# A change to a kernel

A Trainium2 kernel in raw Bass. Each change is traced through the code before it is run; then its result is given, and at the end why.

## The inputs

From the reference program:

~~~python
kernel_name = 'mk_xattn_seq_d1_seqx_r4_1e631f'
~~~

The reference program's inputs, by name, type and shape:

~~~text
x: float32 [32, 256, 256]
ctx_768: float32 [32, 256, 192]
L0_xattn_ln1_g: float32 [256]
L0_xattn_ln1_b: float32 [256]
L0_xattn_ln2_g: float32 [256]
L0_xattn_ln2_b: float32 [256]
L0_xattn_ln3_g: float32 [256]
L0_xattn_ln3_b: float32 [256]
L0_xattn_sa_wq: float32 [256, 1024]
L0_xattn_sa_wk: float32 [256, 1024]
L0_xattn_sa_wv: float32 [256, 1024]
L0_xattn_sa_wo: float32 [1024, 256]
L0_xattn_sa_bo: float32 [256]
L0_xattn_ca_wq: float32 [256, 1024]
L0_xattn_ca_wk: float32 [192, 1024]
L0_xattn_ca_wv: float32 [192, 1024]
L0_xattn_ca_wo: float32 [1024, 256]
L0_xattn_ca_bo: float32 [256]
L0_xattn_ff_w1: float32 [256, 2048]
L0_xattn_ff_b1: float32 [2048]
L0_xattn_ff_w2: float32 [1024, 256]
L0_xattn_ff_b2: float32 [256]
~~~

## The kernel

This version passes the check below. Parts that the changes do not touch are left out, as marked.

~~~python
from contextlib import ExitStack
from concourse import mybir
F32 = mybir.dt.float32
F32R = mybir.dt.float32r
ALU = mybir.AluOpType
ACT = mybir.ActivationFunctionType
AX_X = mybir.AxisListType.X
P = 128
D = 256
DK = D // P
S = 256
IT = S // P
H = 16
DH = 64
DA = H * DH
PAIRS = H // 2
HALF = PAIRS // 2
BEGUN = 4
WHOLE = 3
FF_WHOLE = 2
STEPS = PAIRS // 2
RING = 4
BLK = 32
NB = P // BLK
ROWS = 2 * IT
BANKS = 3
MOVES = 16 * NB * NB
STAGES = 4
EPS = 1e-5
SCALE = DH ** -0.5
DFF = 4 * D
FT = DFF // P
WCOLS = 2048
FILL, START, STEADY, LAST, DRAIN = ("nxt",), ("cur", "nxt"), ("prv", "cur", "nxt"), ("prv", "cur"), ("prv",)
LEFT, RIGHT = slice(0, DH), slice(DH, 2 * DH)
STEP_UNITS = (
    ((("v", 0, 0), "cur"), (("qk", 2), "cur"), (("qk", 3), "cur"), (("v", 0, 1), "cur")),
    ((("qk", 4), "cur"), (("qk", 5), "cur"), (("wo", 0), "prv")),
    ((("v", 1, 0), "cur"), (("x",), "nxt"), (("qk", 6), "cur"), (("qk", 7), "cur"), (("v", 1, 1), "cur")),
    ((("qk", 0), "nxt"), (("qk", 1), "nxt"), (("wo", 1), "prv")),
)
ORDER = [user for step in STEP_UNITS for user in step]
assert len(ORDER) % BANKS == 0 and len(STEP_UNITS) == STEPS
def bank_of(unit):
    return [u for u, _ in ORDER].index(unit) % BANKS
def by_tensor(b):
    return isinstance(b, int) and b < WHOLE
def user_before(t, unit, batches):
    place = [u for u, _ in ORDER].index(unit)
    if not isinstance(t, int):
        place -= BANKS
        while ORDER[place] == (("x",), "nxt"):
            place -= BANKS
        u, part = ORDER[place]
        return u, batch_of(t - 1 if place < 0 else t, part)
    while t >= -1:
        place -= BANKS
        if place < 0:
            place, t = place + len(ORDER), t - 1
        u, part = ORDER[place]
        if t >= -1 and 0 <= batch_of(t, part) < batches and (u != ("x",) or by_tensor(batch_of(t, part))):
            return u, batch_of(t, part)
    return None
def attended(t, n, parts):
    part, step = ("prv", n + 2) if n < 2 else ("cur", n - 2)
    return (batch_of(t, part), step) if part in parts else None
def attended_before(t, n, parts):
    if n:
        return attended(t, n - 1, parts)
    return (t - 1, 1) if "prv" in parts else None
def moved(t, n, parts):
    if n:
        return (t, n - 1) if "cur" in parts else None
    return (t - 1, STEPS - 1) if "prv" in parts else None
def two_steps_before(b, n):
    return (b, n - 2) if n >= 2 else (b - 1, n + 2)
def batch_of(t, part):
    return t - 1 if part == "prv" else t if part == "cur" else t + 1
def at_least(eng, sem, value):
    if not (isinstance(value, int) and value <= 0):
        eng.wait_ge(sem, value)
def over_batches(eng, batches, iteration):
    iteration(0, START, 0)
    with eng.Fori(1, batches - 4, 2) as t:
        for i in range(2):
            iteration(t + i if i else t, STEADY, (1 + i) % 2)
    for t in (batches - 3, batches - 2):
        iteration(t, STEADY, t % 2)
    iteration(batches - 1, LAST, 1)
    iteration(batches, DRAIN, 0)
PIECES = (("qk", 0), ("v", 0), ("qk", 2), ("qk", 4), ("v", 1), ("qk", 6), ("wo", 0), ("wo", 1))
def columns(piece):
    kind, i = piece
    if kind == "qk":
        return (0, 1), slice(i * P, (i + 2) * P)
    if kind == "v":
        return (2,), slice(i * HALF * P, (i + 1) * HALF * P)
    return (3,), None
def columns_of(w, piece, slot):
    _, cols = columns(piece)
    if cols is None:
        return w[:, slot, piece[1] * DA:(piece[1] + 1) * DA]
    return w[:, slot, :].rearrange("p (k n) -> p k n", k=DK)[:, :, cols]
def block_kernel(nc, x, ctx, ln1_g, ln1_b, ln2_g, ln2_b, ln3_g, ln3_b, sa_wq, sa_wk, sa_wv, sa_wo, sa_bo,
                 ca_wq, ca_wk, ca_wv, ca_wo, ca_bo, ff_w1, ff_b1, ff_w2, ff_b2, out):
    B = x.shape[0]
    DC = ca_wk.shape[0]
    stack = ExitStack()
    with stack:
        def sb(name, shape, dt=F32):
            return stack.enter_context(nc.sbuf_tensor(name, shape, dt))
        def psum(name, shape):
            return stack.enter_context(nc.psum_tensor(name, shape, F32))
        def sem(name):
            return stack.enter_context(nc.semaphore(name))
        x_sa = nc.dram_tensor("x_sa_dram", (B, S, D), F32).ap()
        x_ca = nc.dram_tensor("x_ca_dram", (B, S, D), F32).ap()
        rows_t = nc.dram_tensor("rows_t_dram", (DK, P, S), F32).ap()
        s_ps = psum("s_ps", [P, 2, 2, IT * S])
        unit_ps = psum("unit_ps", [P, BANKS, 2 * S])
        o_ps = psum("o_ps", [P, 2, S])
        w_hi = sb("w_hi", [P, 4, WCOLS], F32R)
        w_lo = sb("w_lo", [P, 4, WCOLS], F32R)
        w_stage = sb("w_stage", [P, STAGES, WCOLS])
        ln_gain = sb("ln_gain", [P, 3, DK])
        ln_bias = sb("ln_bias", [P, 3, DK])
        b1_col = sb("b1_col", [P, 2 * FT])
        out_bias = sb("out_bias", [P, 3, D])
        ident = sb("ident", [P, P])
        neg_half = sb("neg_half", [P, IT])
        eps = sb("eps", [P, IT])
        x_ln = sb("x_ln", [P, IT, D])
        x_n = sb("x_n", [P, IT, D])
        ctx_in = sb("ctx_in", [P, DK, S])
        x_res = sb("x_res", [P, IT, D])
        x_rb = sb("x_rb", [P, IT, D])
        x_out = sb("x_out", [P, IT, D])
# ... lines 138 to 162 left out
        PARAMS = 16 * 8
# ... lines 164 to 166 left out
        param_ld = sem("param_ld")
        piece_ld = [sem(f"piece_ld{i}") for i in range(len(PIECES))]
        ca_ld = sem("ca_ld")
        ff_ld = [sem(f"ff_ld{i}") for i in range(3)]
        w_hi_done = sem("w_hi_done")
        w_lo_done = sem("w_lo_done")
        ff_hi_done = sem("ff_hi_done")
        ff_lo_done = sem("ff_lo_done")
        ff_w2_lo = sem("ff_w2_lo")
        class NormSemaphores:
            def __init__(self, name):
                self.x_ld = sem(f"{name}_x_ld")
                self.res_ld = sem(f"{name}_res_ld")
                self.stored = sem(f"{name}_stored")
                self.bn_done = sem(f"{name}_bn_done")
                self.stats_done = sem(f"{name}_stats_done")
                self.eps_done = sem(f"{name}_eps_done")
                self.rstd_ready = sem(f"{name}_rstd_ready")
                self.ln_done = sem(f"{name}_ln_done")
                self.x_full = sem(f"{name}_x_full")
                self.row_blocks = sem(f"{name}_row_blocks")
                self.rows_st = sem(f"{name}_rows_st")
                self.rows_ld = sem(f"{name}_rows_ld")
                self.x_hi = sem(f"{name}_x_hi")
                self.x_lo = sem(f"{name}_x_lo")
                self.xrb_done = sem(f"{name}_xrb_done")
        class Pass:
            def __init__(self, name, norm, x_in, x_to, has_ctx, weights, first, by_act):
                self.by_act = by_act
                self.norm, self.x_in, self.x_to, self.has_ctx, self.first = norm, x_in, x_to, has_ctx, first
                self.weights = weights
                self.kv = 1 if has_ctx else 0
                self.pieces_before = first // B * len(PIECES)
                self.pt_ld = [sem(f"{name}_pt_ld{i}") for i in range(2)]
        class Attention(NormSemaphores):
            def __init__(self, name):
                super().__init__(name)
                self.ctx_ld = sem(f"{name}_ctx_ld")
                self.ctx_hi = sem(f"{name}_ctx_hi")
                self.ctx_lo = sem(f"{name}_ctx_lo")
                self.h_done = sem(f"{name}_h_done")
                self.qk_full = sem(f"{name}_qk_full")
                self.qk_hi = sem(f"{name}_qk_hi")
                self.qk_lo = sem(f"{name}_qk_lo")
                self.v_full = sem(f"{name}_v_full")
                self.v_done = sem(f"{name}_v_done")
                self.s_full = sem(f"{name}_s_full")
                self.max_done = sem(f"{name}_max_done")
                self.exp_done = sem(f"{name}_exp_done")
                self.inv_done = sem(f"{name}_inv_done")
                self.norm_done = sem(f"{name}_norm_done")
                self.blocks_done = sem(f"{name}_blocks_done")
                self.o_full = sem(f"{name}_o_full")
                self.a_hi_done = sem(f"{name}_a_hi_done")
                self.a_lo_done = sem(f"{name}_a_lo_done")
                self.wo_full = sem(f"{name}_wo_full")
                self.wo_done = sem(f"{name}_wo_done")
            def bank_free(self, eng, t, unit):
                user = user_before(t, unit, 2 * B)
                if user:
                    (kind, *rest), b = user
                    if kind == "qk":
                        at_least(eng, self.qk_lo, b * PAIRS + rest[0] + 1)
                    elif kind == "v":
                        at_least(eng, self.v_done, b * 4 + 2 * rest[0] + rest[1] + 1)
                    elif kind == "wo":
                        at_least(eng, self.wo_done, b * 2 + rest[0] + 1)
                    else:
                        at_least(eng, self.h_done, b + 1)
        class FeedForwardPass(NormSemaphores):
            def __init__(self, name, norm, x_in):
                super().__init__(name)
                self.norm, self.x_in = norm, x_in
                self.h_done = sem(f"{name}_h_done")
                self.p_full = sem(f"{name}_p_full")
                self.gate_done = sem(f"{name}_gate_done")
                self.hid_done = sem(f"{name}_hid_done")
                self.u_hi = sem(f"{name}_u_hi")
                self.u_lo = sem(f"{name}_u_lo")
                self.w2_full = sem(f"{name}_w2_full")
                self.y_done = sem(f"{name}_y_done")
        sa = Pass("sa", 0, x, x_sa, False, (sa_wq, sa_wk, sa_wv, sa_wo), 0, 3)
        ca = Pass("ca", 1, x_sa, x_ca, True, (ca_wq, ca_wk, ca_wv, ca_wo), B, 4)
        at = Attention("at")
        ff = FeedForwardPass("ff", 2, x_ca)
        SCALES = (SCALE, 1.0, 1.0, 1.0)
        TOTAL = 2 * B
        def pass_of(b, home):
            return home if not isinstance(b, int) else sa if b < B else ca
        def over_attention(eng, iteration):
            iteration(-1, FILL, sa)
            iteration(0, START, sa)
            iteration(1, STEADY, sa)
            with eng.Fori(2, B - 2, 1) as t:
                iteration(t, STEADY, sa)
            for t in (B - 2, B - 1, B, B + 1):
                iteration(t, STEADY, sa if t < B else ca)
            with eng.Fori(B + 2, TOTAL - 2, 1) as t:
                iteration(t, STEADY, ca)
            iteration(TOTAL - 2, STEADY, ca)
            iteration(TOTAL - 1, LAST, ca)
            iteration(TOTAL, DRAIN, ca)
        def landed(b, n, home):
            ph = pass_of(b, home)
            return ph.pt_ld[n % 2], MOVES * (2 * (b - ph.first) + n // 2 + 1)
        w1_v = ff_w1.rearrange("(k p) n -> p k n", p=P)
        ff_weights = (w1_v[:, 0, :], w1_v[:, 1, :], ff_w2.rearrange("(k p) n -> p k n", p=P))
        assert DC - P == P // 2
        def hi_first(t, n):
            return {(-1, 0): [0], (-1, 3): [2], (0, 0): [3]}.get((t, n), []) if isinstance(t, int) else []
        def placed(t, n, own, second):
            if not isinstance(t, int):
                return []
            return own.get((t, n), []) + [len(PIECES) + i for i in second.get((t - B, n), [])]
        def hi_last(t, n):
            return placed(t, n, {(-1, 1): [1], (0, 0): [4, 5], (0, 1): [6], (0, 2): [7]},
                          {(-1, 0): [0], (-1, 1): [1, 2], (-1, 2): [3], (-1, 3): [4], (0, 0): [5], (0, 2): [6], (1, 0): [7]})
        def lo_first(t, n):
            return placed(t, n, {(-1, 1): [0], (-1, 3): [1, 2], (0, 0): [3], (0, 1): [4]}, {})
        def lo_last(t, n):
            return placed(t, n, {(0, 1): [5], (0, 2): [6], (0, 3): [7]},
                          {(-1, 1): [0], (-1, 2): [1, 2], (-1, 3): [3], (0, 0): [4], (0, 1): [5], (0, 3): [6], (1, 1): [7]})
        def by_blocks(t, parts):
            return parts in (STEADY,) and "nxt" in parts
        def rows_ahead(t, parts):
            return parts in (START, STEADY) and not (isinstance(t, int) and t + 2 >= B)
        def norms(t, parts, home):
            if parts == FILL:
                return [(at, sa, 0, 0)]
            if parts == START:
                return [(at, sa, 1, 0), (at, sa, 2, 2)]
            if parts == LAST:
                return [(ff, ff, 0, 0)]
            return [] if isinstance(t, int) and t + 2 >= TOTAL else [(at, pass_of(t + 2, home), t + 2, 0)]
        def blocks_ahead(t, parts):
            return parts == STEADY and not (isinstance(t, int) and t + 2 >= TOTAL)
        def blocks_next(t, parts):
            return "nxt" in parts and not by_tensor(t + 1)
        def shuffled(rows):
            return rows.rearrange("p (k c j) -> p k j c", c=BLK, j=NB)
        def straight(rows):
            return rows.rearrange("p (k j c) -> p k j c", c=BLK, j=NB)
        def tiles(a):
            return a.rearrange("(i p) d -> p i d", p=P)
        def f32(a):
            return a.bitcast(F32)
        def load_norm(eng, i, g, b, done):
            eng.dma_start(ln_gain[:, i, :], g.rearrange("(k p) -> p k", p=P), allow_slow_non_contiguous=True).then_inc(done, 16)
            eng.dma_start(ln_bias[:, i, :], b.rearrange("(k p) -> p k", p=P), allow_slow_non_contiguous=True).then_inc(done, 16)
        block = stack.enter_context(nc.Block())
        @block.sync
        def _(sp):
            def load_piece(i):
                for slot in columns(PIECES[i])[0]:
                    w = sa.weights[slot].rearrange("(k p) n -> p k n", p=P)
                    _, cols = columns(PIECES[i])
                    if cols is None:
                        half = PIECES[i][1]
                        sp.dma_start(columns_of(w_stage, PIECES[i], slot).rearrange("p (k n) -> p k n", k=HALF),
                                     w[:, half * HALF:(half + 1) * HALF, :]).then_inc(piece_ld[i], 16)
                    else:
                        sp.dma_start(columns_of(w_stage, PIECES[i], slot), w[:, :, cols]).then_inc(piece_ld[i], 16)
            def load_cross_weight(slot):
                w = ca.weights[slot]
                sp.wait_ge(w_lo_done, len(PIECES))
                if w.shape[0] == DC:
                    last = slice(DA, 2 * DA)
# ... lines 334 to 339 left out
            def load_ff_weight(k):
                w, dst = ff_weights[k], w_stage[:, k, :]
                sp.wait_ge(w_lo_done, 2 * len(PIECES))
                if len(w.shape) == 3:
                    dst = dst.rearrange("p (k n) -> p k n", k=w.shape[1])
                sp.dma_start(dst, w).then_inc(ff_ld[k], 16)
            def in_register(value):
                return value if isinstance(value, int) else sp.to_reg(value)
            def load_rows(b, rows):
                normalised, stored = in_register(b), in_register(16 * (b + B + 1))
                sp.wait_ge(ff.ln_done, normalised)
                sp.wait_ge(at.stored, stored)
                sp.dma_start(x_ln[:], rows).then_inc(ff.x_ld, 16)
            def store_row_blocks(sems, b, whole):
                sp.wait_ge(sems.row_blocks, b - whole + 1)
                sp.dma_start(rows_t.rearrange("k p x -> p k x"),
                             row_blocks[:].rearrange("p (k j) r -> p k (j r)", k=DK)).then_inc(sems.rows_st, 16)
            def load_rows_transposed(sems, b, whole):
                stored, shifted = in_register(16 * (b - whole + 1)), in_register(b)
                sp.wait_ge(sems.rows_st, stored)
                sp.wait_ge(sems.h_done, shifted)
                sp.dma_start(rows_in[:].rearrange("p k (q r) -> p k q r", q=NB),
                             rows_t.rearrange("k (q c) (j r) -> (c j) k q r", q=NB, j=NB)).then_inc(sems.rows_ld, 16)
            def load_context(ph, b):
                at_least(sp, at.ctx_lo, 2 * (b - ph.first))
                sp.dma_start(ctx_in[:], ctx[b - ph.first].rearrange("(k p) s -> p k s", p=P)).then_inc(at.ctx_ld, 16)
            def move_blocks(b, n, home):
                freed, ready = b * STEPS + n - 1, b * PAIRS + 2 * n + 2
                if not isinstance(b, int):
                    freed, ready = sp.to_reg(freed), sp.to_reg(ready)
                at_least(sp, at.o_full, freed)
# ... lines 371 to 375 left out
            def attention_iteration(t, parts, home):
                if "nxt" in parts and (ph := pass_of(t + 1, home)).has_ctx:
                    load_context(ph, t + 1)
                if blocks_next(t, parts):
                    load_rows_transposed(at, t + 1, WHOLE)
                for n in range(STEPS):
                    if n == 3 and "prv" in parts:
                        ph = pass_of(t - 1, home)
                        sp.wait_ge(at.wo_done, 2 * t)
                        sp.dma_start(tiles(ph.x_to[t - 1 - ph.first]), x_out[:]).then_inc(at.stored, 16)
                    if n == 3 and blocks_ahead(t, parts):
                        store_row_blocks(at, t + 2, WHOLE)
                    if "cur" in parts:
                        ph = pass_of(t, home)
                        move_blocks(t, n, home)
                        if n == 1:
                            at_least(sp, at.xrb_done, t)
                            sp.dma_start(x_res[:], tiles(ph.x_in[t - ph.first])).then_inc(at.res_ld, 16)
                    if isinstance(t, int) and t == 1:
                        load_cross_weight(n)
                    for k in {(B + 1, 2): [0], (B + 1, 3): [1], (TOTAL - 1, 0): [2]}.get((t, n), []) if isinstance(t, int) else []:
                        load_ff_weight(k)
                    if parts == LAST and n == 2:
                        load_rows(1, tiles(x_ca[1]))
                    if parts == DRAIN and n == 0:
                        sp.wait_ge(at.xrb_done, TOTAL)
                        sp.dma_start(x_res[:], tiles(x_ca[0])).then_inc(ff.res_ld, 16)
            sp.dma_start(x_ln[:], tiles(x[0])).then_inc(at.x_ld, 16)
            load_piece(0)
            for i in range(1, len(PIECES)):
                load_piece(i)
            load_norm(sp, 1, ln2_g, ln2_b, param_ld)
# ... lines 408 to 430 left out
        def _(pe):
            def three(a_hi, a_lo, b_hi, b_lo):
                return [(a_hi, b_hi), (a_hi, b_lo), (a_lo, b_hi)]
            def product(dst, terms, start=True, stop=True):
                for n, (a, b) in enumerate(terms):
                    last = nc.tensor.matmul(dst, a, b, start=start and n == 0, stop=stop and n == len(terms) - 1)
                return last
            def scores(t, m):
                g = t * PAIRS + m
                r = m % RING
                if m % 2 == 0:
                    pe.wait_ge(at.qk_lo, g + 2)
                at_least(pe, at.exp_done, g - 1)
                for it in range(IT):
                    rows = slice(it * P, (it + 1) * P)
                    for n, (q, k) in enumerate(((qk_hi, qk_hi), (qk_hi, qk_lo), (qk_lo, qk_hi))):
                        for hd, part in enumerate((LEFT, RIGHT)):
                            last = nc.tensor.matmul(s_ps[:, m % 2, hd, it * S:(it + 1) * S], q[part, r, 0, rows],
                                                    k[part, r, 1, :], start=n == 0, stop=n == 2)
                last.then_inc(at.s_full, 1)
            def attend(b, n, home):
                pe.wait_ge(*landed(b, n, home))
                pe.wait_ge(at.v_done, 4 * b + (2 if n < STEPS // 2 else 4))
                at_least(pe, at.a_lo_done, b * STEPS + n)
                for i in range(2):
                    p = pT[:, n % 2, i, :, :].rearrange("p a (j h i c) -> p j h i a c", j=IT, h=2, i=IT)
                    for jt in range(IT):
                        for hd, part in enumerate((LEFT, RIGHT)):
                            last = nc.tensor.matmul(o_ps[part, i, :], v_f[:, jt, 2 * (2 * n + i) + hd, :], p[:, jt, hd],
                                                    start=jt == 0, stop=jt == IT - 1)
                last.then_inc(at.o_full, 1)
            def projection(slot, cols, side, tokens):
                terms = []
                for k in range(DK):
                    w = slice(k * DA + cols.start, k * DA + cols.stop)
                    if side == 1 and k == DK - 1:
                        terms += [(w_hi[:, slot, w], hT_hi[:, side, k, tokens]), (w_lo[:, slot, w], hT_hi[:, side, k, tokens])]
                    else:
                        terms += three(w_hi[:, slot, w], w_lo[:, slot, w], hT_hi[:, side, k, tokens], hT_lo[:, side, k, tokens])
                return terms
            def run_unit(t, home, unit, part):
                b = batch_of(t, part)
                ph = pass_of(b, home)
                first = isinstance(b, int) and b == ph.first
                bank = unit_ps[:, bank_of(unit), :]
                at.bank_free(pe, t, unit)
                if unit[0] == "qk":
                    m = unit[1]
                    if m == 0:
                        pe.wait_ge(at.x_lo, b + 1)
                        if ph.has_ctx:
                            pe.wait_ge(at.ctx_lo, 2 * (b - ph.first + 1))
                    if first and m % 2 == 0:
                        pe.wait_ge(w_lo_done, ph.pieces_before + PIECES.index(("qk", m)) + 1)
                    cols = slice(m * P, (m + 1) * P)
                    product(bank[:, 0:S], projection(0, cols, 0, slice(0, S)))
                    product(bank[:, S:2 * S], projection(1, cols, ph.kv, slice(0, S))).then_inc(at.qk_full, 1)
                elif unit[0] == "v":
                    _, c, jt = unit
                    if first and jt == 0:
                        pe.wait_ge(w_lo_done, ph.pieces_before + PIECES.index(("v", c)) + 1)
                    rows = slice(jt * P, (jt + 1) * P)
                    cols = slice(c * HALF * P, (c + 1) * HALF * P)
                    product(bank, [(h, w) for w, h in projection(2, cols, ph.kv, rows)]).then_inc(at.v_full, 1)
                elif unit[0] == "wo":
                    half = unit[1]
                    if first:
                        pe.wait_ge(w_lo_done, ph.pieces_before + PIECES.index(("wo", half)) + 1)
                    pe.wait_ge(at.a_lo_done, b * STEPS + 2 * half + 2)
                    for it in range(IT):
                        rows = slice(it * P, (it + 1) * P)
                        last = product(bank[:, it * D:(it + 1) * D],
                                       [term for m in range(half * HALF, (half + 1) * HALF)
                                        for term in three(a_hi[:, m, rows], a_lo[:, m, rows], w_hi[:, 3, m * D:(m + 1) * D],
                                                          w_lo[:, 3, m * D:(m + 1) * D])])
                    last.then_inc(at.wo_full, 1)
                else:
                    pe.wait_ge(at.ln_done, b + 1)
                    for k in range(DK):
                        for it in range(IT):
                            last = nc.tensor.transpose(bank[:, k * S + it * P:k * S + (it + 1) * P],
                                                       x_n[:, it, k * P:(k + 1) * P], ident[:])
                    last.then_inc(at.x_full, 1)
            def hidden(t, m, parity):
                g = t * FT + m
                if m == 0:
                    pe.wait_ge(ff.x_lo, t + 1)
                at_least(pe, ff.hid_done, g - 3)
                for half in range(2):
                    cols = slice(half * DFF + m * P, half * DFF + (m + 1) * P)
                    last = product(s_ps[:, m % 4 // 2, m % 2, half * S:(half + 1) * S],
                                   [term for k in range(DK) for term in three(w_hi[:, k, cols], w_lo[:, k, cols],
                                                                              hT_hi[:, parity, k, :], hT_lo[:, parity, k, :])])
                last.then_inc(ff.p_full, 1)
            def down(b, m):
                pe.wait_ge(ff.u_lo, b * FT + m + 1)
                if m == 0:
                    at_least(pe, ff.y_done, IT * b)
                for it, bank in enumerate((unit_ps[:, 0, :], unit_ps[:, 1, :])):
                    rows = slice(it * P, (it + 1) * P)
                    last = product(bank[:, 0:D], three(a_hi[:, m, rows], a_lo[:, m, rows],
                                                       w_hi[:, 2, m * D:(m + 1) * D], w_lo[:, 2, m * D:(m + 1) * D]),
                                   start=m == 0, stop=m == FT - 1)
                    if m == FT - 1:
                        last.then_inc(ff.w2_full, 1)
            def transpose_rows(b):
                pe.wait_ge(ff.ln_done, b + 1)
                for k in range(DK):
                    for it in range(IT):
                        last = nc.tensor.transpose(unit_ps[:, 2, k * S + it * P:k * S + (it + 1) * P],
                                                   x_n[:, it, k * P:(k + 1) * P], ident[:])
                last.then_inc(ff.x_full, 1)
            def end_attention():
                last = TOTAL - 1
                pe.wait_ge(at.wo_done, 2 * last)
                transpose_rows(0)
                run_unit(TOTAL, ca, ("wo", 0), "prv")
                attend(last, 2, ca)
                pe.wait_ge(ff_lo_done, 2)
                pe.wait_ge(at.exp_done, TOTAL * PAIRS)
                for m in range(BEGUN - 1):
                    hidden(0, m, 0)
                attend(last, 3, ca)
                hidden(0, BEGUN - 1, 0)
                run_unit(TOTAL, ca, ("wo", 1), "prv")
            def attention_iteration(t, parts, home):
                if parts == DRAIN:
                    end_attention()
                    return
                for n in range(STEPS):
                    if "cur" in parts:
                        scores(t, 2 * n)
                        scores(t, 2 * n + 1)
                    for unit, part in STEP_UNITS[n]:
                        if part in parts and (unit != ("x",) or by_tensor(t + 1)):
                            run_unit(t, home, unit, part)
                    if behind := attended(t, n, parts):
                        attend(*behind, home)
            pe.wait_ge(const_ready, 4)
            over_attention(pe, attention_iteration)
            def iteration(t, parts, parity):
                for m in range(FT):
                    if "cur" in parts and not (parts == START and m < BEGUN):
                        hidden(t, m, parity)
                    if m == BEGUN + 1 and parts == START:
                        pe.wait_ge(at.wo_done, 2 * TOTAL)
                        transpose_rows(1)
                    if m < 2 and "prv" in parts:
                        down(t - 1, m + FT - 2)
                    if m == BEGUN and parts == START:
                        pe.wait_ge(at.wo_done, 2 * TOTAL - 1)
                        pe.wait_ge(ff_w2_lo, 1)
                    if "cur" in parts:
                        for d in {4: (0,), 5: (1,), 6: (2, 3), 7: (4, 5)}.get(m, ()) if parts == START else (m - 2,) if m >= 2 else ():
                            down(t, d)
            over_batches(pe, B, iteration)
        @block.scalar
        def _(act):
            def split_piece(p):
                i = p % len(PIECES)
                act.wait_ge(piece_ld[i], 16 * len(columns(PIECES[i])[0]))
                if p >= len(PIECES):
                    act.wait_ge(ca_ld, 16 * 8)
                    kind, j = PIECES[i]
                    if kind == "qk":
                        act.wait_ge(at.qk_full, (B - 1) * PAIRS + j + 2)
                    elif kind == "v":
                        act.wait_ge(at.v_full, 4 * (B - 1) + 2 * j + 2)
                    else:
                        act.wait_ge(at.wo_full, 2 * (B - 1) + j + 1)
                for slot in columns(PIECES[i])[0]:
                    op = nc.scalar.activation(columns_of(w_hi, PIECES[i], slot), columns_of(w_stage, PIECES[i], slot), ACT.Copy,
                                              scale=SCALES[slot])
                op.then_inc(w_hi_done, 1)
            def split_ff_weight(k):
                act.wait_ge(ff_ld[k], 16)
                nc.scalar.activation(w_hi[:, k, :], w_stage[:, k, :], ACT.Copy).then_inc(ff_hi_done, 1)
            def load_rows(sems, ph, b):
                at_least(act, sems.ln_done, b)
                if sems is ff:
                    act.wait_ge(at.ln_done, TOTAL)
                    act.wait_ge(at.stored, 16 * (B + 1))
                elif ph is ca:
                    act.wait_ge(at.stored, 16 * (b - B + 1))
                rows = ph.x_in[0 if sems is ff else b - ph.first]
                whole = sems is ff or by_tensor(b)
                act.dma_start(x_ln[:], tiles(rows) if whole else rows.rearrange("(p i) d -> p i d", i=IT)).then_inc(sems.x_ld, 16)
            def normalise(sems, b):
                act.wait_ge(sems.x_ld, 16 * (b + 1))
                act.wait_ge(sems.rstd_ready, b + 1)
                whole = sems is ff or by_tensor(b)
                if whole:
                    at_least(act, sems.x_full, b)
# ... lines 624 to 631 left out
            def scale_rows(b, home):
                g = pass_of(b, home).norm
                act.wait_ge(at.rows_ld, 16 * (b - WHOLE + 1))
                act.wait_ge(at.x_lo, b)
                for k in range(DK):
                    op = nc.scalar.activation(hT[:, k, :].rearrange("p (q r i) -> p q i r", q=NB, i=IT),
                                              rows_in[:, k, :].rearrange("p (q i r) -> p q i r", q=NB, i=IT),
                                              ACT.Identity, bias=ln_bias[:, g, k:k + 1], scale=ln_gain[:, g, k:k + 1])
                op.then_inc(at.h_done, 1)
            def exponentials(t, m):
                act.wait_ge(at.max_done, t * PAIRS + m + 1)
                at_least(act, at.blocks_done, t * PAIRS + m - 1)
                for r in range(ROWS):
                    op = nc.scalar.activation(probs[:, m % 2, r, :], s_ps[:, m % 2, r // IT, r % IT * S:(r % IT + 1) * S],
                                              ACT.Exp, bias=neg_max[:, m % RING, r:r + 1],
                                              accum_out=row_sum[:, m % RING, r:r + 1])
                op.then_inc(at.exp_done, 1)
            def attended_hi(b, n):
                act.wait_ge(at.o_full, b * STEPS + n + 1)
                if n % 2 == 0:
                    at_least(act, at.wo_full, 2 * b - 2 + n // 2 + 1)
                nc.scalar.copy(a_hi[:, 2 * n:2 * n + 2, :], o_ps[:]).then_inc(at.a_hi_done, 1)
            def move_blocks(b, n, home):
                act.wait_ge(at.blocks_done, b * PAIRS + 2 * n + 2)
                at_least(act, at.o_full, b * STEPS + n - 1)
                for i in range(pass_of(b, home).by_act):
                    j = NB - 1
                    act.dma_start(pT[j * BLK:(j + 1) * BLK, n % 2, :, i, :],
                                  blocks[i * BLK:(i + 1) * BLK, n % 2, :, j, :]).then_inc(landed(b, n, home)[0], 16)
            def split_inputs(b, home):
                ph = pass_of(b, home)
                at_least(act, at.v_full, 4 * b)
                if ph.has_ctx:
                    act.wait_ge(at.ctx_ld, 16 * (b - ph.first + 1))
                    at_least(act, at.ctx_lo, 2 * (b - ph.first))
                    nc.scalar.copy(hT_hi[:, 1, :, :], ctx_in[:]).then_inc(at.ctx_hi, 1)
                act.wait_ge(at.h_done, b + 1)
                nc.scalar.copy(hT_hi[:, 0, :, :], hT[:]).then_inc(at.x_hi, 1)
            def evacuated_early(n):
                return [unit for unit in STEP_UNITS[n] if unit[0][0] in ("qk", "v")][:2 if n % 2 == 0 else 1]
            def split_unit(t, unit, part):
                b = batch_of(t, part)
                bank = unit_ps[:, bank_of(unit), :]
                if unit[0] == "qk":
                    act.wait_ge(at.qk_full, b * PAIRS + unit[1] + 1)
                    nc.scalar.copy(qk_hi[:, unit[1] % RING, :, :],
                                   bank.rearrange("p (a s) -> p a s", a=2)).then_inc(at.qk_hi, 1)
                elif unit[0] == "v":
                    _, c, jt = unit
                    act.wait_ge(at.v_full, 4 * b + 2 * c + jt + 1)
                    at_least(act, at.o_full, b * STEPS - 2 + 2 * c)
                    nc.scalar.copy(v_f[:, jt, c * PAIRS:(c + 1) * PAIRS, :],
                                   bank.rearrange("p (h d) -> p h d", d=DH)).then_inc(at.v_done, 1)
            def gelu(t, m):
                g = t * FT + m
                act.wait_ge(ff.p_full, g + 1)
                at_least(act, ff.hid_done, g - 1)
                nc.scalar.activation(gate[:, m % 2, :], s_ps[:, m % 4 // 2, m % 2, S:2 * S], ACT.Gelu,
                                     bias=b1_col[:, FT + m:FT + m + 1]).then_inc(ff.gate_done, 1)
            def hidden_hi(t, m):
                act.wait_ge(ff.hid_done, t * FT + m + 1)
                nc.scalar.copy(a_hi[:, m, :], hid[:, m % 2, :]).then_inc(ff.u_hi, 1)
            def rows_hi(b, side):
                act.wait_ge(ff.h_done, b + 1)
                nc.scalar.copy(hT_hi[:, side, :, :], hT[:]).then_inc(ff.x_hi, 1)
            def end_attention():
                last = TOTAL - 1
                attended_hi(last, 1)
                act.wait_ge(at.qk_full, TOTAL * PAIRS)
                split_ff_weight(0)
                move_blocks(last, 3, ca)
                split_ff_weight(1)
                act.wait_ge(at.v_full, 4 * TOTAL)
                rows_hi(0, 0)
                split_ff_weight(2)
                attended_hi(last, 2)
                act.wait_ge(param_ld, PARAMS)
                gelu(0, 0)
                gelu(0, 1)
                hidden_hi(0, 0)
                attended_hi(last, 3)
            def attention_iteration(t, parts, home):
# ... lines 714 to 716 left out
                for sems, ph, b, s in norms(t, parts, home):
                    if s == 0 and parts != FILL:
                        load_rows(sems, ph, b)
                for n in range(STEPS):
                    units = [unit for unit in STEP_UNITS[n] if unit[1] in parts]
                    if behind := attended_before(t, n, parts):
                        attended_hi(*behind)
# ... lines 724 to 734 left out
                    for unit in units:
                        if unit not in evacuated_early(n):
                            split_unit(t, *unit)
                    if n == 1 and blocks_next(t, parts):
                        scale_rows(t + 1, home)
                    for sems, ph, b, s in norms(t, parts, home):
                        if n == (2 if isinstance(t, int) and t == 1 else s + 1):
                            if sems is ff:
                                act.wait_ge(at.row_blocks, TOTAL - WHOLE)
                            normalise(sems, b)
                        if n == 1 and s == 2:
                            load_rows(sems, ph, b)
                    if n == 2 and "nxt" in parts and parts != FILL:
                        split_inputs(t + 1, home)
                    if ready := moved(t, n, parts):
# ... lines 750 to 754 left out
            def iteration(t, parts, parity):
                for m in range(FT):
                    if "cur" in parts and not (parts == START and m < 2):
                        gelu(t, m)
                        if m:
                            hidden_hi(t, m - 1)
                        if m == FT - 1:
                            hidden_hi(t, m)
                    if "nxt" in parts and m == (FT - 2 if parts == START else FT - 3):
                        rows_hi(t + 1, 1 - parity)
            over_batches(act, B, iteration)
        @block.vector
        def _(dve):
            def split_piece(p):
                i = p % len(PIECES)
                dve.wait_ge(w_hi_done, p + 1)
                for slot in columns(PIECES[i])[0]:
                    op = nc.vector.scalar_tensor_tensor(columns_of(w_lo, PIECES[i], slot), columns_of(w_stage, PIECES[i], slot),
                                                        SCALES[slot], f32(columns_of(w_hi, PIECES[i], slot)), ALU.mult, ALU.subtract)
                op.then_inc(w_lo_done, 1)
            def split_ff_weight(k):
                dve.wait_ge(ff_hi_done, k + 1)
                nc.vector.tensor_tensor(w_lo[:, k, :], w_stage[:, k, :], f32(w_hi[:, k, :]), ALU.subtract).then_inc(ff_lo_done, 1)
            def norm_statistics(ph, b):
                dve.wait_ge(ph.x_ld, 16 * (b + 1))
                for it in range(IT):
                    op = nc.vector.bn_stats(bn[:, it, :], x_ln[:, it, :])
                op.then_inc(ph.bn_done, 1)
            def norm_moments(ph):
                for it in range(IT):
                    op = nc.vector.bn_aggr(mean_var[:, it, :], bn[:, it, :])
                op.then_inc(ph.stats_done, 1)
            def normalise(ph, b):
                whole = isinstance(b, int) and b < FF_WHOLE
                dve.wait_ge(ph.stats_done, b + 1)
                dve.wait_ge(ph.rstd_ready, b + 1)
                for it in range(IT):
                    op = nc.vector.tensor_scalar(shuffled(x_n[:, it, :]) if whole else x_n[:, it, :],
                                                 straight(x_ln[:, it, :]) if whole else x_ln[:, it, :],
                                                 mean_var[:, it, 0:1], rstd[:, it:it + 1], ALU.subtract, ALU.mult)
                op.then_inc(ph.ln_done, 1)
            def transpose_rows(sems, b):
                dve.wait_ge(sems.ln_done, b + 1)
                nc.vector.transpose(row_blocks[:].rearrange("p e (i r) -> p i e r", i=IT),
                                    x_n[:].rearrange("p i (e c) -> p i e c", c=BLK)).then_inc(sems.row_blocks, 1)
            def scale_shift(ph, k, src):
                return nc.vector.tensor_scalar(hT[:, k, :], src, ln_gain[:, ph.norm, k:k + 1], ln_bias[:, ph.norm, k:k + 1],
                                               ALU.mult, ALU.add)
            def maxima(t, m):
                dve.wait_ge(at.s_full, t * PAIRS + m + 1)
                nc.vector.tensor_reduce(neg_max[:, m % RING, :], s_ps[:, m % 2, :, :].rearrange("p h (i j) -> p (h i) j", j=S),
                                        AX_X, ALU.max, negate=True).then_inc(at.max_done, 1)
            def invert_sums(t, m):
                dve.wait_ge(at.exp_done, t * PAIRS + m + 1)
                nc.vector.reciprocal(row_inv[:, m % RING, :], row_sum[:, m % RING, :]).then_inc(at.inv_done, 1)
            def transpose_blocks(t, m, home):
                n = m // 2
                dve.wait_ge(at.norm_done, t * PAIRS + m + 1)
                b, k = two_steps_before(t, n)
                if m % 2 == 0 and not (isinstance(b, int) and b < 0):
                    dve.wait_ge(*landed(b, k, home))
                nc.vector.transpose(blocks[:, n % 2, m % 2, :, :].rearrange("p b (j r c) -> p r j b c", j=IT, c=BLK),
                                    probs[:, m % 2, :, :].rearrange("p r (j b c) -> p r j b c", j=IT, c=BLK)
                                    ).then_inc(at.blocks_done, 1)
            def attended_lo(b, n):
                dve.wait_ge(at.a_hi_done, b * STEPS + n + 1)
                nc.vector.tensor_tensor(a_lo[:, 2 * n:2 * n + 2, :], o_ps[:], f32(a_hi[:, 2 * n:2 * n + 2, :]),
                                        ALU.subtract).then_inc(at.a_lo_done, 1)
            def qk_remainders(b, m):
                dve.wait_ge(at.qk_hi, b * PAIRS + m + 1)
                nc.vector.tensor_tensor(qk_lo[:, m % RING, :, :],
                                        unit_ps[:, bank_of(("qk", m)), :].rearrange("p (a s) -> p a s", a=2),
                                        f32(qk_hi[:, m % RING, :, :]), ALU.subtract).then_inc(at.qk_lo, 1)
            def scale_inputs(b, home):
                dve.wait_ge(at.x_full, b + 1)
                at_least(dve, at.x_lo, b)
                for k in range(DK):
                    op = scale_shift(pass_of(b, home), k, unit_ps[:, bank_of(("x",)), k * S:(k + 1) * S])
                op.then_inc(at.h_done, 1)
            def x_remainder(b):
                dve.wait_ge(at.x_hi, b + 1)
                nc.vector.tensor_tensor(hT_lo[:, 0, :, :], hT[:], f32(hT_hi[:, 0, :, :]), ALU.subtract).then_inc(at.x_lo, 1)
            def context_remainder(b):
                dve.wait_ge(at.ctx_hi, b - ca.first + 1)
                nc.vector.tensor_tensor(hT_lo[:, 1, 0, :], ctx_in[:, 0, :], f32(hT_hi[:, 1, 0, :]), ALU.subtract).then_inc(at.ctx_lo, 1)
            def project_out(b, half):
                dve.wait_ge(at.wo_full, 2 * b + half + 1)
                if half == 0:
                    dve.wait_ge(at.xrb_done, b + 1)
                    at_least(dve, at.stored, 16 * b)
                else:
                    dve.wait_ge(at.wo_done, 2 * b + 1)
                other = x_out if half else x_rb
                nc.vector.tensor_tensor(x_out[:], unit_ps[:, bank_of(("wo", half)), :].rearrange("p (i d) -> p i d", d=D),
                                        other[:], ALU.add).then_inc(at.wo_done, 1)
            def gated(t, m):
                g = t * FT + m
                dve.wait_ge(ff.gate_done, g + 1)
                at_least(dve, ff.u_lo, g - 1)
                nc.vector.scalar_tensor_tensor(hid[:, m % 2, :], s_ps[:, m % 4 // 2, m % 2, 0:S], b1_col[:, m:m + 1],
                                               gate[:, m % 2, :], ALU.add, ALU.mult).then_inc(ff.hid_done, 1)
            def scale_rows(b):
                dve.wait_ge(ff.rows_ld, 16 * (b - 1))
                for k in range(DK):
                    op = nc.vector.tensor_scalar(hT[:, k, :].rearrange("p (q r i) -> p q i r", q=NB, i=IT),
                                                 rows_in[:, k, :].rearrange("p (q i r) -> p q i r", q=NB, i=IT),
                                                 ln_gain[:, 2, k:k + 1], ln_bias[:, 2, k:k + 1], ALU.mult, ALU.add)
                op.then_inc(ff.h_done, 1)
            def rows_lo(b, side):
                dve.wait_ge(ff.x_hi, b + 1)
                nc.vector.tensor_tensor(hT_lo[:, side, :, :], hT[:], f32(hT_hi[:, side, :, :]), ALU.subtract).then_inc(ff.x_lo, 1)
            def scale_transposed(b):
                dve.wait_ge(ff.x_full, b + 1)
                for k in range(DK):
                    op = scale_shift(ff, k, unit_ps[:, 2, k * S:(k + 1) * S])
                op.then_inc(ff.h_done, 1)
            def end_attention():
                last = TOTAL - 1
                transpose_blocks(last, PAIRS - 1, ca)
                attended_lo(last, 1)
                split_ff_weight(0)
                scale_transposed(0)
                split_ff_weight(1)
                rows_lo(0, 0)
                project_out(last, 0)
                attended_lo(last, 2)
                norm_statistics(ff, 1)
                gated(0, 0)
                dve.wait_ge(ff.bn_done, 2)
                norm_moments(ff)
                gated(0, 1)
                attended_lo(last, 3)
                gated(0, 2)
                dve.wait_ge(ff.x_full, 1)
                normalise(ff, 1)
                gated(0, 3)
                project_out(last, 1)
            def attention_iteration(t, parts, home):
                if parts == DRAIN:
                    end_attention()
                    return
                if isinstance(t, int) and t == 1:
                    dve.wait_ge(param_ld, PARAMS)
                for n in range(STEPS):
                    pairs = [(batch_of(t, part), unit[1]) for unit, part in STEP_UNITS[n] if unit[0] == "qk" and part in parts]
                    for sems, ph, b, s in norms(t, parts, home):
                        if n == s + 1:
# ... lines 902 to 911 left out
                    if n == 3 and parts == FILL:
                        x_remainder(t + 1)
                    if n != 1 or parts == FILL:
                        for p in lo_first(t, n):
                            split_piece(p)
                    if "cur" in parts:
                        invert_sums(t, 2 * n)
                    if n == 2 and "nxt" in parts and by_tensor(t + 1):
                        if parts == FILL:
                            dve.wait_ge(norm_ld, 16 * 2)
# ... lines 922 to 938 left out
                    if "cur" in parts:
                        transpose_blocks(t, 2 * n, home)
                    if n == 2 and "nxt" in parts and parts != FILL:
                        x_remainder(t + 1)
                        if pass_of(t + 1, home).has_ctx:
# ... lines 944 to 949 left out
            def iteration(t, parts, parity):
                for m in range(FT):
                    if m == FT - 2 and rows_ahead(t, parts):
                        dve.wait_ge(ff.bn_done, t + 3)
                    if (m == FT - 2 and by_blocks(t, parts)) or (m == FT - 1 and parts == START):
                        rows_lo(t + 1, 1 - parity)
                    if "cur" in parts and not (parts == START and m < BEGUN):
                        gated(t, m)
                    if m == 0 and by_blocks(t, parts):
# ... lines 959 to 974 left out
                if parts == START:
                    dve.wait_ge(at.stored, 16 * TOTAL)
            over_batches(dve, B, iteration)
        @block.gpsimd
        def _(pool):
# ... lines 980 to 987 left out
            def deviation(ph, b):
                pool.wait_ge(ph.stats_done, b + 1)
                nc.gpsimd.tensor_tensor(var_eps[:], mean_var[:, :, 1], eps[:], ALU.add).then_inc(ph.eps_done, 1)
                nc.gpsimd.tensor_tensor(neg_mean[:], zero[:], mean_var[:, :, 0], ALU.subtract).then_inc(ph.eps_done, 1)
                pool.wait_ge(ph.eps_done, 3 * b + 2)
                nc.gpsimd.tensor_tensor(rstd[:], var_eps[:], neg_half[:], ALU.pow).then_inc(ph.eps_done, 1)
                pool.wait_ge(ph.eps_done, 3 * b + 3)
                nc.gpsimd.tensor_tensor(ln_shift[:], neg_mean[:], rstd[:], ALU.mult).then_inc(ph.rstd_ready, 1)
            def residual(ph, b, bias):
                pool.wait_ge(ph.res_ld, 16 * (b + 1))
                if ph is not ff:
                    at_least(pool, ph.wo_done, 2 * b - 1)
                nc.gpsimd.tensor_tensor(x_rb[:], x_res[:], out_bias[:, bias:bias + 1, :].broadcast_to([P, IT, D]),
                                        ALU.add).then_inc(ph.xrb_done, 1)
            def normalise(t, m):
                pool.wait_ge(at.inv_done, t * PAIRS + m + 1)
                nc.gpsimd.tensor_tensor(probs[:, m % 2, :, :], probs[:, m % 2, :, :],
                                        row_inv[:, m % RING, :].unsqueeze(2).broadcast_to([P, ROWS, S]),
                                        ALU.mult).then_inc(at.norm_done, 1)
            def context_remainders(b):
                c = b - ca.first
                pool.wait_ge(at.norm_done, (b - 1) * PAIRS + 6)
                pool.wait_ge(at.ctx_hi, c + 1)
                nc.gpsimd.tensor_tensor(hT_hi[RIGHT, 1, 1, :], ctx_in[RIGHT, 1, :], f32(hT_hi[RIGHT, 1, 1, :]),
                                        ALU.subtract).then_inc(at.ctx_lo, 1)
                pool.wait_ge(at.ctx_lo, 2 * c + 2)
            def hidden_lo(t, m):
                pool.wait_ge(ff.u_hi, t * FT + m + 1)
                nc.gpsimd.tensor_tensor(a_lo[:, m, :], hid[:, m % 2, :], f32(a_hi[:, m, :]), ALU.subtract).then_inc(ff.u_lo, 1)
            def end_attention():
                residual(at, TOTAL - 1, ca.norm)
                pool.wait_ge(ff_hi_done, 3)
                nc.gpsimd.tensor_tensor(w_lo[:, 2, :], w_stage[:, 2, :], f32(w_hi[:, 2, :]), ALU.subtract).then_inc(ff_w2_lo, 1)
            def attention_iteration(t, parts, home):
                if parts == DRAIN:
                    end_attention()
                    return
                if isinstance(t, int) and t == 1:
                    pool.wait_ge(param_ld, PARAMS)
                for n in range(STEPS):
                    if "prv" in parts and n == 1:
                        residual(at, t - 1, pass_of(t - 1, home).norm)
# ... lines 1030 to 1032 left out
                    if "cur" in parts:
                        normalise(t, 2 * n)
                        normalise(t, 2 * n + 1)
                    if n == 2 and "nxt" in parts and pass_of(t + 1, home).has_ctx:
                        context_remainders(t + 1)
            over_attention(pool, attention_iteration)
# ... lines 1039 to 1051 left out
_INS = ["x", "ctx_768"] + ["L0_xattn_" + n for n in (
    "ln1_g ln1_b ln2_g ln2_b ln3_g ln3_b sa_wq sa_wk sa_wv sa_wo sa_bo ca_wq ca_wk ca_wv ca_wo ca_bo "
    "ff_w1 ff_b1 ff_w2 ff_b2").split()]
_BY_BLOCK = "ln1_g ln1_b ln2_g ln2_b ln3_g ln3_b sa_wq sa_wk sa_wv ca_wq ff_w1".split()
def kernel(**inputs):
# ... lines 1057 to 1059 left out
    from concourse.bass_utils import run_bass_kernel_spmd as _run
    nc = _bacc.Bacc("TRN2", target_bir_lowering=False, num_devices=1)
    arrays, args = {}, []
    for name in _INS:
# ... lines 1064 to 1071 left out
        args.append(nc.dram_tensor(f"in_{name}_dram", a.shape, _mybir.dt.from_np(a.dtype), kind="ExternalInput").ap())
    shape = arrays["in_x_dram"].shape
    args.append(nc.dram_tensor("out_dram", shape, F32, kind="ExternalOutput").ap())
# ... lines 1075 to 1078 left out
~~~

## The check

Each version is built for the chip and then run in the instruction-level simulator with its race detector on. The run must end, and the outputs must be finite and agree with the reference within bounds. A version can fail by a data race, a semaphore race, a deadlock, NaN or inf, wrong values, a read of memory that it has not written, or a refusal by the build. The simulator fills memory that was never written with NaN and refuses most reads of bytes that still belong to an earlier tile.

## Change 1, to the kernel above

~~~diff
--- before.py
+++ after.py
@@ -40,26 +40,30 @@
     ((("qk", 0), "nxt"), (("qk", 1), "nxt"), (("wo", 1), "prv")),
 )
 ORDER = [user for step in STEP_UNITS for user in step]
-assert len(ORDER) % BANKS == 0 and len(STEP_UNITS) == STEPS
+BANK_OF = {("v", 0, 0): 0, ("qk", 2): 2, ("qk", 3): 1, ("v", 0, 1): 0,
+           ("qk", 4): 2, ("qk", 5): 1, ("wo", 0): 0,
+           ("v", 1, 0): 2, ("x",): 0, ("qk", 6): 1, ("qk", 7): 0, ("v", 1, 1): 2,
+           ("qk", 0): 1, ("qk", 1): 0, ("wo", 1): 2}
+assert set(BANK_OF) == {u for u, _ in ORDER} and len(STEP_UNITS) == STEPS
 def bank_of(unit):
-    return [u for u, _ in ORDER].index(unit) % BANKS
+    return BANK_OF[unit]
 def by_tensor(b):
     return isinstance(b, int) and b < WHOLE
 def user_before(t, unit, batches):
     place = [u for u, _ in ORDER].index(unit)
-    if not isinstance(t, int):
-        place -= BANKS
-        while ORDER[place] == (("x",), "nxt"):
-            place -= BANKS
-        u, part = ORDER[place]
-        return u, batch_of(t - 1 if place < 0 else t, part)
-    while t >= -1:
-        place -= BANKS
+    while not isinstance(t, int) or t >= -1:
+        place -= 1
         if place < 0:
             place, t = place + len(ORDER), t - 1
         u, part = ORDER[place]
-        if t >= -1 and 0 <= batch_of(t, part) < batches and (u != ("x",) or by_tensor(batch_of(t, part))):
-            return u, batch_of(t, part)
+        if bank_of(u) != bank_of(unit):
+            continue
+        b = batch_of(t, part)
+        if not isinstance(t, int):
+            if u != ("x",):
+                return u, b
+        elif t >= -1 and 0 <= b < batches and (u != ("x",) or by_tensor(b)):
+            return u, b
     return None
 def attended(t, n, parts):
     part, step = ("prv", n + 2) if n < 2 else ("cur", n - 2)
@@ -245,7 +249,7 @@
                 self.u_lo = sem(f"{name}_u_lo")
                 self.w2_full = sem(f"{name}_w2_full")
                 self.y_done = sem(f"{name}_y_done")
-        sa = Pass("sa", 0, x, x_sa, False, (sa_wq, sa_wk, sa_wv, sa_wo), 0, 3)
+        sa = Pass("sa", 0, x, x_sa, False, (sa_wq, sa_wk, sa_wv, sa_wo), 0, 4)
         ca = Pass("ca", 1, x_sa, x_ca, True, (ca_wq, ca_wk, ca_wv, ca_wo), B, 4)
         at = Attention("at")
         ff = FeedForwardPass("ff", 2, x_ca)
@@ -542,7 +546,7 @@
                 last.then_inc(ff.x_full, 1)
             def end_attention():
                 last = TOTAL - 1
-                pe.wait_ge(at.wo_done, 2 * last)
+                pe.wait_ge(at.v_done, 4 * TOTAL)
                 transpose_rows(0)
                 run_unit(TOTAL, ca, ("wo", 0), "prv")
                 attend(last, 2, ca)
~~~

### Trace

1. Hunks in order.
- `BANK_OF` replaces index % 3. Bank 0: v00, v01, wo0, x, qk7, qk1. Bank 1: qk3, qk5, qk6, qk0. Bank 2: qk2, qk4, v10, v11, wo1.
- `user_before` walks back one unit at a time and skips other banks.
- `sa` gets `by_act` 4 instead of 3, which concerns the pT moves and `pt_ld`.
- PE `end_attention` waits `at.v_done >= 4 * TOTAL` where it waited `at.wo_done >= 2 * last`, just before `transpose_rows(0)`.

2. Does the walk return the true previous user for integers?
- FILL, t=-1: x(0) finds nothing in bank 0. qk0 finds nothing in bank 1. qk1 passes qk7 (batch -1, refused) and finds x(0), so it waits `h_done >= 1`.
- t=0: v00 goes to place -1, becomes 14 with t=-1, skips wo1 (bank 2) and returns qk1 of batch 0, `qk_lo >= 2`. qk2 reaches only units with negative batches and ends at t=-2 with None.
- t=1: x (batch 2) returns wo0 of batch 0, `wo_done >= 1`. qk7 returns x of batch 2, `h_done >= 3`.
- Each of these is the nearest live user in its bank.

3. Does it hold for a loop register? The body starts at t=2, so x of batch t+1 >= 3 is never run on PE, and skipping x is right. v00 returns qk1 of batch t. qk2 returns wo1 at t-1, batch t-2, so it waits `wo_done >= 2(t-2)+2 = 2t-2`. qk3 returns qk0, `qk_lo >= 8t+1`. The walk always meets a user, so `while not isinstance(t, int)` ends. Closed.

4. Can the two-unit distances deadlock? qk2 at t waits for project_out(t-2, 1). The printed DVE `end_attention` holds project_out only for `last`, so project_out(TOTAL-2, 1) must belong to the LAST iteration. That is the iteration in which PE ran its wo1, in step 3. With that placement in each trip, it precedes the next trip's qk2 work. x at t=1 waits for project_out(0, 0), whose wo0 ran in PE step 1. The DVE place of that call relative to scale_inputs in step 2 is left out, so this stays unproved, without a printed fault.

5. Early evacuations on ACT: in step 0 v00 and qk2 come first, then qk3 and v01. v01 waits only for v00. In step 2 v10 and qk6 come first, then qk7 and v11, which wait for x or wo0 and for v10. No printed cycle forms.

6. `by_act` 4: the ACT loop is `for i in range(pass_of(b, home).by_act)` with j = 3, so i = 0..3, and NB = 4 bounds both slices. `ca` already uses 4. The count expected is `MOVES` = 256 per step, which is 16 DMAs of 16. ACT gives 4 and SP must give 12. The SP lines of `move_blocks` are left out. The existing `ca` value shows that 4 is a value the code is written to serve, though how SP picks its share is unseen.

7. The last hunk. `transpose_rows(0)` writes `unit_ps[:, 2, ...]`, all 512 fp32 columns of bank 2. Who used bank 2 last? In t = TOTAL-1 (LAST, parts prv and cur), PE runs v11 of batch TOTAL-1 in step 2, then wo1 of batch TOTAL-2 in step 3. wo1 is bank 2 in the new table, as it was before (14 % 3 = 2). The reader of that result is DVE: `nc.vector.tensor_tensor(x_out[:], unit_ps[:, bank_of(("wo", half)), :]...)` incrementing `at.wo_done` to 2(TOTAL-2)+2 = 2(TOTAL-1) = 2*last. That is exactly the removed wait.

8. Does `v_done >= 4*TOTAL` cover it? ACT's copy of v11 brings `v_done` to 4(TOTAL-1)+2+1+1 = 4*TOTAL. The PE wo1 itself had to wait for this through `bank_free`, whose result is v11 of batch TOTAL-1. So the new wait is already satisfied before wo1 is even issued, and it says nothing of DVE's read afterwards.

9. Could another PE wait between wo1 and the transpose order it?
- attend(TOTAL-1, 1) follows wo1. It waits `landed(b, 1)`, from moves made in an earlier step; `v_done`, an ACT count; and `a_lo_done >= 4b+1`, from attended_lo(b, 0), whose input o_ps was finished in step 2.
- `ff.ln_done >= 1` comes from ACT normalise at n == 1 of LAST, before step 3.
- SP's `wait_ge(at.wo_done, 2 * t)` at n == 3 guards the store and the later moves of pair n=3. PE waits for those only in attend(last, 3), after the transpose.
- The one candidate is DVE queue order: if project_out(TOTAL-2, 1) stands ahead of attended_lo(TOTAL-1, 0), the `a_lo_done` wait would imply it. The deciding DVE lines are left out. attended_lo(b, 0) depends on older work than wo1, and `end_attention` likewise puts attended_lo(last, 3) before project_out(last, 1). The printed lines give no closing edge.

10. What would the overlap be? DVE reads bank 2 on all four quadrants while PE transposes write the same bank. The Trainium skill's PSUM page says that TensorE writing and VectorE reading one bank × quadrant together is a collision, and the chip does not arbitrate. The bytes also coincide, so x_out of batch TOTAL-2 could take transposed rows. With a race detector, missing order suffices whatever the timing.

11. Remaining bank hand-offs at the end. wo0 of `last` finds qk7 of batch TOTAL-1 through the walk and waits `qk_lo >= 8*TOTAL`. wo1 of `last` finds wo1 of TOTAL-2 and waits for `wo_done`, but that comes after the transpose. It also waits `a_lo_done >= 4*TOTAL`, which follows `scale_transposed(0)` on DVE, so the transposed rows are read first. `down` on banks 0 and 1 follows `wo_done >= 2*TOTAL-1`; bank 1's last qk6 is evacuated. transpose_rows(1) follows `wo_done >= 2*TOTAL`. These close.

12. Weighing: the table, the walk and the move split hold where printed. The exchanged wait leaves PE's transpose into bank 2 unordered with DVE's read of wo1 for batch TOTAL-2, barring an unseen DVE order. The hidden placement in step 4 is a lesser risk. A data race on PSUM bank 2 is the forecast.

Verdict before the run: it fails with a data race (chance of passing: 14 in 100).

### Result

The version failed with a data race.

~~~text
PsumBankConflict: PSUM bank conflict (core 0): PE WRITE(unit_ps) and the earlier DVE READ(unit_ps) both use PSUM bank 6, partitions 0-31, and nothing orders them: the earlier instruction is DVE instruction #2873 and engine PE is only synchronized with DVE instructions through #2870.
Prior Instruction I-8415 : DVE TensorTensor wait:S[at_wo_done]>=125 out=[dt.float32@x_out_set:[[512, 128], [1, 512]]] in=[dt.float32@unit_ps_set+1024:[[1536, 128], [1, 512]], dt.float32@x_out_set:[[512, 128], [1, 512]]] op=AluOpType.add  update:S[at_wo_done]++1
Current Instruction I-4364 :  PE Matmult wait:S[ff_ln_done]>=1 out=[dt.float32@unit_ps_set+1024:[[1536, 128], [1, 128]]] in=[dt.float32@ident_set:[[128, 128], [1, 128]], dt.float32@x_n_set:[[512, 128], [1, 128]]] start_tensor_calc=True stop_tensor_calc=True is_transpose=True tile_size=(128, 128) tile_position=(0, 0) 
~~~

## Trying a fix

Steps 7 and 8 found this fault: the DVE add waiting for `at_wo_done` at 125 is `project_out(62, 1)`, which raises it to 126, or `2 * last`. The PE transpose after `ff_ln_done` is `transpose_rows(0)`, ordered only through DVE #2870, not #2873.

~~~diff
--- before.py
+++ after.py
@@ -547,5 +547,5 @@
             def end_attention():
                 last = TOTAL - 1
-                pe.wait_ge(at.v_done, 4 * TOTAL)
+                pe.wait_ge(at.wo_done, 2 * last)
                 transpose_rows(0)
                 run_unit(TOTAL, ca, ("wo", 0), "prv")
~~~

The wait for `2 * last` puts the transpose after the DVE read of bank 2, and the `v_done` count is already implied by `bank_free` before that wo1. The add depends on nothing later in PE, so no deadlock should follow. The new bank table and `by_act` of 4 stay, and the run reached the end of attention with both. A hidden fault in the feed-forward part is the remaining risk, a small one, since its other hand-offs close. Chance of passing: 93 in 100.

The patched version passed the check.

The check passed, though the patched version was not run on a chip. The patch cures the fault: the transpose again waits for the DVE read of the bank that it overwrites. It gives up the last hunk and whatever overlap that was to allow, and keeps `BANK_OF`, the new walk and `by_act` 4, none of which was tested alone.

## Why change 1 failed

The rule comes from the code: a PE write may reuse a bank of `unit_ps` only after the last reader of that bank has finished, and here the reader is DVE, not ACT. Before the change, `pe.wait_ge(at.wo_done, 2 * last)` counted that reader's own increment.

A chip is exposed too: the Trainium skill's PSUM page says a TensorE write against a VectorE read of one bank × quadrant is not arbitrated and raises an error. Whether the two overlap in time on a chip was not run.

The trace in hindsight. The forecast was right, by the real cause. Steps 7 and 8 decided it, and both hold.

Steps 4, 6 and 9 rested partly on left-out lines. The first run settles step 9's doubt: no unseen DVE order covers the read. The patched version keeps the bank table, the new walk and `by_act` 4 and passes, so for the simulator the deadlock doubt of step 4 and the SP share of step 6 close as well.

To carry over. When a wait before the reuse of a PSUM bank is exchanged for another semaphore, name the bank's last user and its reader, and check that the new count can be reached only after that reader has finished, by its own increment or by one ordered after it. A count that the last writer itself already needed orders nothing after it.
